# A change to a kernel

A Trainium2 kernel in raw Bass. Each change is traced through the code before it is run; then its result is given, and at the end why.

## The inputs

The reference program's inputs, by name, type and shape:

~~~text
x: float32 [512, 768]
src: int32 [8704]
dst: int32 [8704]
edge_type_3: int32 [8704]
edge_type_4: int32 [8704]
L0_gnn_W1: float32 [768, 6144]
L0_gnn_a_src1: float32 [8, 768]
L0_gnn_a_dst1: float32 [8, 768]
L0_gnn_b1: float32 [6144]
L0_gnn_W2: float32 [6144, 768]
L0_gnn_a_src2: float32 [1, 768]
L0_gnn_a_dst2: float32 [1, 768]
L0_gnn_b2: float32 [768]
L1_gnn_W1: float32 [3, 768, 768]
L1_gnn_q1: float32 [768, 4]
L1_gnn_k1: float32 [768, 4]
L1_gnn_b1: float32 [768]
L1_gnn_W2: float32 [3, 768, 768]
L1_gnn_q2: float32 [768, 1]
L1_gnn_k2: float32 [768, 1]
L1_gnn_b2: float32 [768]
L2_gnn_W1: float32 [4, 768, 768]
L2_gnn_root1: float32 [768, 768]
L2_gnn_b1: float32 [768]
L2_gnn_W2: float32 [4, 768, 768]
L2_gnn_root2: float32 [768, 768]
L2_gnn_b2: float32 [768]
L2_gnn_W3: float32 [4, 768, 768]
L2_gnn_root3: float32 [768, 768]
L2_gnn_b3: float32 [768]
L3_gnn_W1: float32 [768, 768]
L3_gnn_b1: float32 [768]
L3_gnn_W2: float32 [768, 768]
L3_gnn_b2: float32 [768]
~~~

## The kernel

This version passes the check below. Parts that the changes do not touch are left out, as marked.

~~~python
from contextlib import ExitStack
import concourse.bass as bass
import numpy as np
from concourse import mybir
F32 = mybir.dt.float32
F32R = mybir.dt.float32r
BF16 = mybir.dt.bfloat16
F16 = mybir.dt.float16
I16 = mybir.dt.int16
I32 = mybir.dt.int32
ALU = mybir.AluOpType
ACT = mybir.ActivationFunctionType
P = 128
N = 512
D = 768
E = 8704
NB = N // P
KB = D // P
HW = D // 2
HEADS0 = 8
HEADS1 = 4
REL3 = 3
REL4 = 4
CH = E // P
# ... lines 25 to 33 left out
def early_loads(nc, ctx):
    early = ctx.enter_context(nc.sbuf_tensor("early", [P, NB * D + 8 * HW], F32))
# ... lines 36 to 41 left out
    wkq = ctx.enter_context(nc.sbuf_tensor("wkq", [P, KB, 2, 3 * 8], F32R))
    kq_cols = ctx.enter_context(nc.sbuf_tensor("kq_cols", [P, KB, 8], F32))
    hidden_bias = ctx.enter_context(nc.sbuf_tensor("hidden_bias", [P, 3, KB], F32))
    ident = ctx.enter_context(nc.sbuf_tensor("ident", [P, P], F32))
    return {"early": (early, raw_in, res_in), "stores": (stored, last_stored), "counted": counted, "total_stored": total_stored, "ident": ident, "wkq": wkq, "kq_cols": kq_cols, "hidden_bias": hidden_bias}
def split_early(early):
    acc = early[:, 0:NB * D].rearrange("p (m f) -> p m f", m=NB)
# ... lines 49 to 71 left out
def count_and_weigh(nc, shared, x, weights, attn1, bias_rows, counts, masks, flag):
    edges, wkq, hidden_bias = shared["edges"], shared["wkq"], shared["hidden_bias"]
    with ExitStack() as ctx:
        def sb(name, shape, dt):
            return ctx.enter_context(nc.sbuf_tensor(name, shape, dt))
        def sem(name):
            return ctx.enter_context(nc.semaphore(name))
# ... lines 79 to 84 left out
        with nc.sbuf_tensor("chunk_hot", [P, CH, CW], F16) as chunk_hot:
# ... lines 86 to 100 left out
        slot_of = sb("slot_of", [P, CH, 2], F16)
# ... lines 102 to 111 left out
        with nc.sbuf_tensor("slot_hot", [P, CH, P], F16) as slot_hot:
# ... lines 113 to 117 left out
        with nc.sbuf_tensor("fields_hot", [P, CH, 2, CW], F16) as fields_hot:
# ... lines 119 to 133 left out
        with nc.sbuf_tensor("past", [1, BUCKETS - 1, CW], F32) as past:
# ... lines 135 to 144 left out
        ps = ctx.enter_context(nc.psum_tensor("count_ps", [P, 8, N], F32))
# ... lines 146 to 197 left out
        def _(sp):
# ... lines 199 to 209 left out
            acc, w_raw, _ = split_early(early)
# ... lines 211 to 248 left out
        def _(act):
            def copy(dst, src):
                return nc.scalar.activation(dst, src, ACT.Copy)
# ... lines 252 to 266 left out
            for i in range(CHUNKS // 5 + 1):
# ... lines 268 to 272 left out
                if i >= 1:
                    act.wait_ge(squared, i)
                    nc.scalar.activation(dst_hot[:, 5 * i - 1], square[:, (i - 1) % 2], ACT.Relu, bias=1.0, scale=-1.0).then_inc(fifth_ready, 1)
# ... lines 276 to 280 left out
        def _(dve):
# ... lines 282 to 307 left out
            nc.vector.scalar_tensor_tensor(dst_field[:], edge_f[:, 3].unsqueeze(2).to_broadcast([P, CH, 2]), 512.0,
                                           edge_f[:, 1].unsqueeze(2).to_broadcast([P, CH, 2]), ALU.mult, ALU.add).then_inc(setup, 1)
# ... lines 310 to 358 left out
            nc.vector.tensor_tensor(wkq[:, :, 1, 0:8], ps[:, 4, 0:8 * KB].rearrange("p (k v) -> p k v", k=KB),
                                    wkq[:, :, 0, 0:8].bitcast(F32), ALU.subtract).then_inc(wkq_lo, 1)
# ... lines 361 to 418 left out
        def _(pe):
            half = BUCKETS // 2 * CH
            pe.wait_ge(bucket_ready, 1)
            for a in range(2):
                nc.tensor.matmul(ps[:, a, 0:half], before_h[:], in_bucket[:, 4 * a:4 * (a + 1)], start=True, stop=False,
                                 skip_group_check=True)
# ... lines 425 to 463 left out
            def route(i):
                pe.wait_ge(route_ready, i + 1)
                for c in range(i * CH // ROUTE_PIECES, (i + 1) * CH // ROUTE_PIECES):
                    mm = nc.tensor.matmul(sorted_fields, slot_hot[:, c], fields_hot[:, c], start=(c == 0), stop=(c == CH - 1),
                                          skip_group_check=True)
# ... lines 469 to 485 left out
            def count_round(turn, keys, keys_ready, with_dst):
                for c in range(CHUNKS):
# ... lines 488 to 493 left out
                    mm = nc.tensor.matmul(ps[:, bass.ds(bank_of(c, turn), 1)], keys[:, c], dst_hot[:, c], start=False, stop=c == CHUNKS - 1,
                                          skip_group_check=True)
# ... lines 496 to 541 left out
def graph_layers(nc, shared, x, weights, attn0, attn1, attn2, bias_cols, bias_rows, counts, masks, flag, kept, out):
    PASSES = 2 * WEIGHT_BLOCKS
    count_and_weigh(nc, shared, x, weights, attn1, bias_rows, counts, masks, flag)
    wkq, hidden_bias = shared["wkq"], shared["hidden_bias"]
    with ExitStack() as ctx:
        def sb(name, shape, dt):
            return ctx.enter_context(nc.sbuf_tensor(name, shape, dt))
        def sem(name):
            return ctx.enter_context(nc.semaphore(name))
        with nc.sbuf_tensor("last_raw", [P, WT_PIECES, 2, HW], F32) as last_raw:
            pass
        cols_x = sb("cols_x", [P, 2, KB, N], F32R)
        with nc.sbuf_tensor("second_resid", [P, 2, KB * N], F32) as second_resid:
            pass
        wide = [sb("wide0", [P, 2, KB * N], F32R)]
        with nc.sbuf_tensor("first_resid", [P, 2, KB * N], F32) as first_resid:
            pass
        wide += [sb("wide1", [P, 2, KB * N], F32R)]
        with nc.sbuf_tensor("mask_rows", [P, REL3, NB, N], BF16) as mask_rows:
            pass
        wide += [sb("wide2", [P, 2, KB * N], F32R)]
        with nc.sbuf_tensor("fourth_parts", [P, 4, NB, N], I16) as fourth_parts:
# ... lines 564 to 567 left out
        w_pair = sb("w_pair", [P, 2, 2, KB, HW], F32R)
# ... lines 569 to 571 left out
        acc, w_raw, hv = split_early(early)
# ... lines 573 to 579 left out
        alpha = sb("alpha", [P, N], F32R)
        ident = shared["ident"]
# ... lines 582 to 600 left out
        stat = sb("stat", [P, NB, 2], F32)
        sd = sb("sd", [P, 2, NB], F32)
# ... lines 603 to 638 left out
        ps = ctx.enter_context(nc.psum_tensor("ps", [P, 8, N], F32))
# ... lines 640 to 647 left out
        w_low = sem("w_low")
        prod_done = sem("prod_done")
        tile_copied = sem("tile_copied")
# ... lines 651 to 677 left out
        alpha_done = sem("alpha_done")
        alpha_hi = sem("alpha_hi")
        alpha_lo = sem("alpha_lo")
# ... lines 681 to 691 left out
        wkq_ready = sem("wkq_ready")
        p_used = sem("p_used")
        row_done = sem("row_done")
        row_read = sem("row_read")
        turn_done = sem("turn_done")
        turn_hi = sem("turn_hi")
        turn_lo = sem("turn_lo")
# ... lines 699 to 712 left out
        cols_scaled = sem("cols_scaled")
        back_done = sem("back_done")
        back_hi = sem("back_hi")
        back_lo = sem("back_lo")
# ... lines 717 to 722 stand in the diff
        vec_in = sem("vec_in")
        cnt_in = sem("cnt_in")
        mask_in = sem("mask_in")
        b_in = sem("b_in")
# ... lines 727 to 742 left out
        def _(sp):
            def load_pass(j):
                for p in range(3):
                    sp.wait_ge(w_low, j * 3 + (p - 2))
# ... lines 747 to 769 left out
            sp.wait_ge(turn_done, KB)
# ... lines 771 to 784 left out
            sp.wait_ge(prod_done, 4 * 26)
# ... lines 786 to 791 left out
        def _(pool):
            def low_of(dst, whole, high):
                return nc.gpsimd.tensor_tensor(dst, whole, high.bitcast(F32), ALU.subtract)
            def weights_low(slot, count):
                for p in range(3):
                    pool.wait_ge(w_high, count + (p + 1))
                    whole = w_raw[:, p]
                    low_of(w_pair[:, slot, 1, 2 * p, :], whole[:, 0], w_pair[:, slot, 0, 2 * p, :])
                    low_of(w_pair[:, slot, 1, 2 * p + 1, :], whole[:, 1], w_pair[:, slot, 0, 2 * p + 1, :]).then_inc(w_low, 1)
# ... lines 801 to 811 left out
            def relation_low(first_tile, first_pass, ahead=None):
                for r in range(REL3):
                    for u in range(8):
# ... lines 815 to 818 left out
                        pool.wait_ge(tile_copied, first_tile + 8 * r + u + 1)
# ... lines 820 to 828 left out
            for i, (h, s, c) in enumerate(items):
# ... lines 830 to 834 left out
                if c is None:
                    low_of(prob[:, 1, s % 4, :], y_ring1[i % 3], prob[:, 0, s % 4, :]).then_inc(x_lo, 1)
                    if (h, s) == (HEADS1 - 1, REL3 * NB - 1):
                        weights_low(1, 3 * 39)
                        pool.wait_ge(w_low, 3 * 40)
                else:
                    f, part = PIECES[2 * h + c]
                    low_of(cols_x[part, 1, f, :], y_ring1[i % 3][part], cols_x[part, 0, f, :]).then_inc(x_lo, 1)
# ... lines 843 to 848 left out
            for i in range(8):
                m, part = i // 2, slice(i % 2 * HW, (i % 2 + 1) * HW)
                pool.wait_ge(acc_scaled, i + 1)
                nc.gpsimd.tensor_tensor(acc[:, m, part], acc[:, m, part], resid1[:, m, part], ALU.add).then_inc(resid_added, 1)
# ... lines 853 to 856 left out
        def _(pe):
            def product(j, m, left, free, value, turned=None, ready=None):
                if free is not None:
                    pe.wait_ge(free, value)
                for k in range(KB):
                    if turned is not None and m == 0:
                        pe.wait_ge(turn_lo, turned + k + 1)
                    if ready is not None:
                        pe.wait_ge(ready[0], ready[1] + k + 1)
                    if m == 0 and k % 2 == 0:
                        pe.wait_ge(w_low, j * 3 + (k // 2 + 1))
                    for a, b in ((0, 0), (0, 1), (1, 0)):
                        mm = nc.tensor.matmul(ps[:, m, 0:HW], left[:, a, k, m * P:(m + 1) * P], w_pair[:, slot_of[0], b, k, :],
                                              start=(k == 0 and a + b == 0), stop=(k == KB - 1 and a == 1))
                mm.then_inc(prod_done, 1)
            slot_of = [0]
            def turn_small(table, width):
                for m in range(NB):
                    mm = nc.tensor.transpose(ps[0:width, 6, m * P:(m + 1) * P], table[:, m, :], ident[:])
                mm.then_inc(misc_done, 1)
            def turn_source():
                for m in range(NB):
                    mm = nc.tensor.transpose(ps[0:2, 6, m * P:(m + 1) * P], kc[:, 0, m, :], ident[:])
                mm.then_inc(misc_done, 1)
            def spread_source():
                nc.tensor.matmul(ps[:, 7, :], pick[:, 0:1].to_broadcast([P, P]), alpha[:], start=True, stop=True).then_inc(misc_done, 1)
# ... lines 883 to 897 stand in the diff
            turn(0, free=(last_read, middle_read))
            def turn_weights(g, base=0):
                if g >= 2:
                    pe.wait_ge(wt_copied, base + g - 1)
                for unit in range(2 * g, 2 * g + 2):
# ... lines 903 to 906 left out
                    for a in range(2):
                        column = (unit % 2) * 2 * P + a * P
                        mm = nc.tensor.transpose(ps[:, 4 + g % 2, column:column + P], raw[:, a, ft * P:(ft + 1) * P], ident[:])
# ... lines 910 to 998 left out
            def out_by_chunk(x_head, j, behind):
                for m in range(NB):
                    pe.wait_ge(acc_added, x_head * 8 + (4 + m + 1))
                for k in range(KB):
                    pe.wait_ge(x_lo, x_head * 10 + (4 + k + 1))
                    if k % 2 == 0:
                        pe.wait_ge(w_low, j * 3 + (k // 2 + 1))
                    for m in range(NB):
# ... lines 1007 to 1009 left out
                        if k == KB - 1:
                            mm.then_inc(prod_done, 1)
# ... lines 1012 to 1017 left out
            def eighth_head(h, j):
# ... lines 1019 to 1025 left out
                def turned():
# ... lines 1027 to 1053 left out
            nc.tensor.transpose(ps[0:1, 6, 0:P], most[:], ident[:]).then_inc(most_turned, 1)
# ... lines 1055 to 1098 left out
            def row_sums(source, weights_of, x_base, first_sem, first_value, units, small=(), dotted=None, late=None):
# ... lines 1100 to 1119 left out
                for m in range(NB):
                    pe.wait_ge(row_read, units + m)
# ... lines 1122 to 1129 left out
            def block_sums(source, weights_of, x_base, banks, side, before_tile, small=()):
                for i in range(side):
                    before_tile(i)
                for s in range(NB):
                    pe.wait_ge(x_lo, x_base + s + 1)
                    for m in range(NB):
                        for a in range(2):
                            mm = nc.tensor.matmul(ps[:, 5, 2 * m:2 * m + 2], weights_of[:, a, s, m * P:(m + 1) * P], ones[:, 0:2],
                                                  start=(s + m + a == 0), stop=(s + a == NB), skip_group_check=True)
                    if s == NB - 1:
                        mm.then_inc(misc_done, 1)
                    for i in range(side):
                        m, n = i // 2, i % 2
                        for a, b in ((0, 0), (0, 1), (1, 0)):
                            mm = nc.tensor.matmul(ps[:, banks[i], 0:HW], weights_of[:, a, s, m * P:(m + 1) * P],
                                                  source[:, b, s, n * HW:(n + 1) * HW],
                                                  start=(s + a + b == 0), stop=(s == NB - 1 and a == 1), skip_group_check=True)
# ... lines 1147 to 1159 left out
            def attention_tile(i):
                if i < 2:
                    pe.wait_ge(acc_added, 69 + FIRST_BANK[i])
                elif i == 4:
                    pe.wait_ge(wk_hi, 2)
                elif i >= 6:
# ... lines 1166 to 1172 stand in the diff
                    turn_source()
# ... lines 1174 to 1187 stand in the diff
                                          start=True, stop=True)
                mm.then_inc(alpha_cols, 1)
            def spread_relation(i):
                r, h = i // HEADS1, i % HEADS1
                if i >= 2:
                    pe.wait_ge(max_done, 9 + i - 1)
                v = 8 * r + h
                nc.tensor.matmul(ps[:, (7, 4)[i % 2], :], sel[0:112, v:v + 1].to_broadcast([112, P]), alpha[0:112, :],
                                 start=True, stop=True).then_inc(spread_done, 1)
            def turn_all_uv():
                pe.wait_ge(uv_ready, 10)
                for m in range(NB):
                    mm = nc.tensor.transpose(ps[0:48, 6, m * P:(m + 1) * P], uvc[:, 48 * m:48 * (m + 1)], ident[:])
                mm.then_inc(misc_done, 24)
            def spread_one(g, w):
                v = 2 * g + w
                return nc.tensor.matmul(ps[:, 6 + g % 2, :], sel[:, v:v + 1].to_broadcast([P, P]), alpha[:],
                                        start=True, stop=True)
            def spread_v(g):
                if g >= 2:
                    pe.wait_ge(x_pre, tile_at((g - 2) // REL3, (g - 2) % REL3 * NB + NB - 1) + 1)
                spread_one(g, 1).then_inc(v_done, 1)
            def spread_u(g):
                pe.wait_ge(vb_ready, 10 + g)
                spread_one(g, 0).then_inc(u_done, 1)
            for r in range(REL3):
# ... lines 1214 to 1233 stand in the diff
                        pe.wait_ge(q_ready, 30)
                        spread_v(0)
                    elif t == 18:
                        spread_u(0)
                        spread_v(1)
                    elif t == 19:
                        spread_u(1)
            pe.wait_ge(tile_copied, 86)
            rounds = REL3 * HEADS1
            for g in range(rounds):
                h, r = g // REL3, g % REL3
# ... lines 1245 to 1250 left out
                elif h == 1 and r == 0:
                    pe.wait_ge(tile_copied, 88)
                for s in range(NB):
                    if s == 1 and g + 2 < rounds:
                        spread_v(g + 2)
                    elif s == 2 and g + 2 < rounds:
                        spread_u(g + 2)
                    pe.wait_ge(x_lo, tile_at(h, r * NB + s) + 1)
                    begin, end = r == 0 and s == 0, r == REL3 - 1 and s == NB - 1
# ... lines 1260 to 1267 left out
            def first_product(j, tiles, chunks):
                for m in tiles:
                    for k in chunks:
                        if m == 0 and k % 2 == 0:
                            pe.wait_ge(w_low, j * 3 + (k // 2 + 1))
# ... lines 1273 to 1275 left out
                    if chunks[-1] == KB - 1:
                        mm.then_inc(prod_done, 1)
# ... lines 1278 to 1325 left out
            def third_tile(i):
                if i == 0:
                    pe.wait_ge(row_read, 20)
                elif 3 <= i < 7:
                    pe.wait_ge(row_read, 18 + i)
                elif i == 7:
                    pe.wait_ge(row_read, 24 + 1)
            block_sums(rows[2], prob, 148, LAST_BANK, LAST_SIDE, third_tile)
            def turn_back(ready, count):
                pe.wait_ge(ready, count + 1)
# ... lines 1336 to 1364 left out
            def source_sums(number, cnt, split, banks):
# ... lines 1366 to 1373 left out
                for f in range(KB):
                    bank = ps[:, banks[f], :]
                    with pe.If(many > 0):
                        for s in range(NB):
                            for a in range(2):
                                nc.tensor.matmul(bank, rows[0][:, a, s, f * P:(f + 1) * P], prob[:, 1, s, :],
                                                 start=False, stop=False, skip_group_check=True)
                    nc.tensor.matmul(bank, rows[0][:, 1, NB - 1, f * P:(f + 1) * P], prob[:, 0, NB - 1, :],
                                     start=False, stop=True, skip_group_check=True).then_inc(edge_done, 1)
# ... lines 1383 to 1390 left out
            def layer_product(j, left, added, turned=None, ready=None):
                for u in range(8):
                    n, m = u // 4, u % 4
                    slot_of[0] = n
                    product(j + n, m, left, acc_added, added + 4 * n - 4 + m + 1, turned=turned if u == 0 else None,
                            ready=ready if u == 0 else None)
            def column_product(j, left, begin, end, turned=None, back=None, ready=None, meanwhile={}):
                for f in range(KB):
                    n, part = f // 3, slice(f % 3 * P, (f % 3 + 1) * P)
                    for k in range(KB):
                        if turned is not None and f == 0:
                            pe.wait_ge(turn_lo, turned + k + 1)
                        if ready is not None and f == 0:
                            pe.wait_ge(y_lo, ready + k + 1)
                        if f % 3 == 0 and k % 2 == 0:
                            pe.wait_ge(w_low, (j + n) * 3 + (k // 2 + 1))
                        for a, b in ((0, 0), (0, 1), (1, 0)):
                            mm = nc.tensor.matmul(ps[:, SUM_BANK[f], :], w_pair[:, n, b, k, part], left[:, a, k, :],
                                                  start=(begin and k + a + b == 0), stop=(end and k == KB - 1 and a == 1),
                                                  skip_group_check=True)
                    mm.then_inc(prod_done, 2 if f % 3 == 2 else 1)
                    if back is not None and f >= 1:
                        turn_back(back[0], back[1] + f - 1)
                    if f in meanwhile:
                        meanwhile[f]()
# ... lines 1416 to 1422 stand in the diff
            def first_degrees():
                degrees(0, True)
            def first_sums():
                pe.wait_ge(rows_split, NB * 2)
                edge_sums(0, 1)
            column_product(44, cols_x, True, False, KB * 2, meanwhile={2: first_degrees, 3: first_sums, 4: lambda: next_degrees(0)})
            for layer in range(3):
                for r in range(REL4):
# ... lines 1431 to 1434 left out
                    if r == 0:
                        left, turned = cols_x, KB * (2 + layer)
                    else:
                        pe.wait_ge(y_lo, KB * (4 * layer + r))
                        left, turned = cols_y[(r - 1) % 2], None
                    if layer < 2:
                        more = {KB - 2: lambda: next_degrees(r)} if layer == 0 and r + 1 < REL4 else {}
                        column_product(j, left, r == 0, False, turned, meanwhile=more)
                    else:
                        layer_product(j, left, added, turned)
# ... lines 1445 to 1461 left out
        def _(act):
            def copy(dst, src):
                return nc.scalar.activation(dst, src, ACT.Copy)
            def split_high(j, slot, wait=True):
                for p in range(3):
                    act.wait_ge(raw_in[p], j * 16 + 16)
                    if p == 0 and wait:
                        act.wait_ge(prod_done, j * 4 - 4)
                    copy(w_pair[:, slot, 0, 2 * p:2 * p + 2, :], w_raw[:, p]).then_inc(w_high, 1)
            def copy_tile(j, m, n, q, dst, first=False, lows=None, dots_done=None, direct=False):
                act.wait_ge(prod_done, j * 4 + (m + 1))
                if not first and not direct:
                    act.wait_ge(rows_ready, q - 1 if dots_done is None else dots_done)
# ... lines 1475 to 1478 left out
                copy(dst[:, 0, m, n * HW:(n + 1) * HW], ps[:, m, 0:HW]).then_inc(tile_copied, 1)
            def copy_rows(count, width, bank=6):
                act.wait_ge(misc_done, count)
                copy(q_rows[0:width, :], ps[0:width, bank, :]).then_inc(q_ready, 1)
            def copy_v(count):
                act.wait_ge(misc_done, count)
# ... lines 1485 to 1488 left out
            def copy_uv(count, target):
                act.wait_ge(misc_done, count)
                copy(target[0], ps[:, 7, :])
                copy(target[1], ps[:, 6, :]).then_inc(vb_ready, 1)
            def exponential(w, slot, bias):
                act.wait_ge(x_pre, w + 1)
                nc.scalar.activation(xt[:, slot], xt[:, slot], ACT.Exp, bias=bias).then_inc(x_exp, 1)
            def elu_exponential(w, slot, y, bias, part=slice(0, P)):
                act.wait_ge(x_pre, w + 1)
                nc.scalar.activation(xt[part, slot], xt[part, slot], ACT.Exp)
                nc.scalar.activation(y[part], y[part], ACT.Identity, bias=bias).then_inc(x_exp, 1)
# ... lines 1500 to 1502 left out
            def turn(count, begin=0, end=KB):
                for f in range(begin, end):
                    act.wait_ge(turn_done, count + f + 1)
                    copy(cols_x[:, 0, f, :], ps[:, 4 + f % 4, :]).then_inc(turn_hi, 1)
# ... lines 1507 to 1509 left out
            for p in range(3):
                act.wait_ge(raw_in[p], 16)
                copy(w_pair[:, 0, 0, 2 * p:2 * p + 2, :], w_raw[:, p]).then_inc(w_high, 1)
# ... lines 1513 to 1518 left out
            def head(h, parity, j_rows, j_out, with_next, with_last):
# ... lines 1520 to 1557 left out
                else:
                    split_high(j_rows + 3, 1)
                    act.wait_ge(last_stored, 16 * REL3)
# ... lines 1561 to 1564 left out
                    for a in range(2):
                        copy(wkq[:, :, a, 8 * HEAD_R:8 * (HEAD_R + 1)], late[:, :, a, :]).then_inc(wkq_ready, 1)
# ... lines 1567 to 1571 left out
            for u in range(8):
# ... lines 1573 to 1575 left out
                elif u in (4, 6):
                    act.wait_ge(mask_turned, u - 3)
                    nc.scalar.activation(first_rows(u - 4), turned_masks(u - 4), ACT.Copy, scale=-NEG, bias=NEG).then_inc(mask_act, 1)
            act.wait_ge(mask_turned, NB + 2)
            nc.scalar.activation(mask_rows[:, 2, 0:2], last_masks(0), ACT.Copy, scale=-NEG, bias=NEG).then_inc(mask_act, 1)
# ... lines 1581 to 1592 left out
            for m in range(NB):
                act.wait_ge(acc_added, 64 + NB + m + 1)
                copy(rows[0][:, 0, m, :], acc[:, m, :]).then_inc(rows_top, 1)
# ... lines 1596 to 1606 left out
                if s >= 1:
                    high(80 + s - 1, y_tiles[(s - 1) % 2], prob[:, 0, s - 1, :])
                if s == 2:
                    act.wait_ge(wk_done, 2)
                    copy(hv_rows[0:8, :], ps[0:8, 0:2, :].rearrange("p b n -> p (b n)")[:, 0:D]).then_inc(wk_hi, 1)
# ... lines 1612 to 1617 stand in the diff
            act.wait_ge(wk_turned, 2)
            last_cols = ps[:, 4, 0:8 * KB].rearrange("p (k v) -> p k v", k=KB)
            copy(wkq[:, :, 0, 8 * LAST_R:], last_cols).then_inc(wkq_ready, 1)
            act.wait_ge(b_used, B_ROW_AT[0])
# ... lines 1622 to 1627 stand in the diff
            act.wait_ge(kept_out, 16)
            act.dma_start(acc_flat[:, 2048:].bitcast(BF16).rearrange("p (m n) -> p m n", m=NB), masks[2]).then_inc(mask2_in, 16)
            items = relational_items()
            def exp_item(i):
                if i < len(items):
                    h, s, c = items[i]
                    if c is None:
# ... lines 1635 to 1638 left out
            def high_item(i):
                if i >= 1:
                    h, s, c = items[i - 1]
                    if c is None:
# ... lines 1643 to 1646 left out
                        if s % 4 == 3 and tile // 4 + 2 < REL3 * HEADS1:
                            copy_v1(tile // 4 + 2)
                        if (h, s) == (HEADS1 - 1, REL3 * NB - 1):
                            split_high(39, 1)
                    else:
                        f, part = PIECES[2 * h + c]
                        high(W_AT + i - 1, y_ring1[(i - 1) % 3], cols_x[part, 0, f, :], part)
            for r in range(REL3):
                for u in range(8):
                    n, m = u // 4, u % 4
                    t = 8 * r + u
                    if t == 7:
                        act.wait_ge(max_done, 13)
# ... lines 1660 to 1671 stand in the diff
                        copy(alpha[0:48, :], ps[0:48, 6, :]).then_inc(q_ready, 12)
                    elif t == 17 or t == 18:
                        copy_v1(t - 17)
                    elif t >= 19:
                        exp_item(t - 19)
                        high_item(t - 19)
            for i in range(5, len(items) + 1):
                result_tile = i < len(items) - 1 and items[i][2] is not None
# ... lines 1680 to 1688 left out
            act.dma_start(acc[:, 0:2], attn2.partition_broadcast(P)).then_inc(vec_in, 16)
            act.dma_start(mask[:], masks[1]).then_inc(mask_in, 16)
            for r in range(REL3):
                for u in range(8):
# ... lines 1693 to 1698 left out
                    elif r == 2 and u == 7:
# ... lines 1700 to 1715 left out
            act.wait_ge(prod_done, 4 * 44)
# ... lines 1717 to 1742 left out
            for i in range(8):
                m, part = i // 2, slice(i % 2 * HW, (i % 2 + 1) * HW)
                nc.scalar.activation(acc[:, m, part], acc[:, m, part], ACT.Copy, scale=mx1[:, 1, 0, m:m + 1]).then_inc(acc_scaled, 1)
            def source_high(m):
# ... lines 1747 to 1755 stand in the diff
            keep(1)
            load_count(1, counts[1])
            def edge_high(number, dst):
                for f in range(KB):
# ... lines 1760 to 1762 left out
            def rows_back(count):
                f = count % KB
                act.wait_ge(back_done, count + 1)
                copy(rows[0][:, 0, :, f * P:(f + 1) * P], ps[:, SUM_BANK[f], :].rearrange("p (m n) -> p m n", m=NB)).then_inc(back_hi, 1)
            def finish_columns(i, j, next_weights, keep_columns):
                for f in range(KB + 1):
                    if f < KB:
                        act.wait_ge(prod_done, 4 * j + (f + 1 + (f + 1) // 3))
                        bias = hidden_bias[:, i, f:f + 1]
                        if keep_columns:
                            nc.scalar.activation(cols_x[:, 0, f, :], ps[:, SUM_BANK[f], :], ACT.Relu, bias=bias).then_inc(turn_hi, 1)
                        nc.scalar.activation(cols[:, f, :], ps[:, SUM_BANK[f], :], ACT.Relu, bias=bias).then_inc(cols_done, 1)
# ... lines 1775 to 1779 left out
            for layer in range(3):
# ... lines 1781 to 1784 left out
                for r in range(REL4):
# ... lines 1786 to 1789 left out
                    elif layer == 2:
# ... lines 1791 to 1810 left out
            for m in range(NB):
                block_root(2, m)
                act.wait_ge(acc_ready, 2 * NB + m + 1)
                nc.scalar.activation(rows[0][:, 0, m, :], acc[:, m, :], ACT.Copy, scale=zc[:, 1, m:m + 1]).then_inc(rows_high, 1)
# ... lines 1815 to 1823 left out
            for m in range(NB):
                block_root(3, m)
                act.wait_ge(acc_ready, 3 * NB + m + 1)
                act.dma_start(out[:, m], acc[:, m, :]).then_inc(out_done, 16)
            act.wait_ge(out_done, 16 * NB)
        @block.vector
        def _(dve):
# ... lines 1831 to 1838 left out
            def sub(dst, a, b):
                return nc.vector.tensor_tensor(dst, a, b, ALU.subtract)
            def add(dst, a, b):
                return nc.vector.tensor_tensor(dst, a, b, ALU.add)
            def copy(dst, src):
                return nc.vector.tensor_copy(dst, src)
# ... lines 1845 to 1847 left out
            def f32(ap):
                return ap.bitcast(F32)
            def turn(count, begin=0, end=KB):
                for f in range(begin, end):
                    dve.wait_ge(turn_hi, count + f + 1)
                    sub(cols_x[:, 1, f, :], ps[:, 4 + f % 4, :], f32(cols_x[:, 0, f, :])).then_inc(turn_lo, 1)
            def split_tile(q, m, n, dst, dots, dotted=None, direct=False):
                dve.wait_ge(tile_copied, q + 1)
# ... lines 1856 to 1871 left out
            def source_columns(term, scaled=None, h=0):
# ... lines 1873 to 1878 left out
                sub(low_part, term, high).then_inc(kc_ready, 1)
# ... lines 1880 to 1909 left out
            def weigh(w, slot, y, count, before=None):
# ... lines 1911 to 1913 left out
                nc.vector.scalar_tensor_tensor(y, xt[:, slot], 1.0, count, ALU.min, ALU.mult).then_inc(x_mid, 1)
            def low(w, y, dst, high, part=slice(0, P)):
                dve.wait_ge(x_hi, w + 1)
                sub(dst, y[part], f32(high)).then_inc(x_lo, 1)
            def elu_start(read, slot, y, bank, bias, before, part=slice(0, P)):
                dve.wait_ge(x_lo, before)
                nc.vector.tensor_tensor(y[part], bank[part], r_den[part], ALU.mult).then_inc(agg_read, 1)
                dve.wait_ge(agg_read, read + 1)
                nc.vector.tensor_scalar(xt[part, slot], y[part], bias, 0.0, ALU.add, ALU.min).then_inc(x_pre, 1)
# ... lines 1923 to 1961 left out
            def product_tile(j, u, into_first=False):
                n, m = u // 4, u % 4
                part = slice(n * HW, (n + 1) * HW)
                dve.wait_ge(prod_done, j * 4 + (u + 1))
                if into_first:
                    copy(acc[:, m, part], ps[:, m, 0:HW]).then_inc(acc_added, 1)
                else:
                    add(acc[:, m, part], acc[:, m, part], ps[:, m, 0:HW]).then_inc(acc_added, 1)
# ... lines 1970 to 1991 left out
            def head(h, parity, j_rows, j_out, with_next, with_last):
# ... lines 1993 to 2025 left out
                if not with_last:
                    dve.wait_ge(wk_hi, 1)
                    sub(wk_row[:, 1, :], ps[0:8, 0:2, :].rearrange("p b n -> p (b n)")[:, 0:D], f32(wk_row[:, 0, :])).then_inc(wk_lo, 1)
                    nc.vector.memset(acc, 0.0).then_inc(acc_added, 8)
# ... lines 2030 to 2041 left out
            def fourth_count():
                dve.wait_ge(fourth_in, 48)
                sub(parts4[:, 0], count16[0], parts4[:, 0]).then_inc(fourth_part, 1)
                for i in range(2):
                    dve.wait_ge(fourth_part, i + 1)
                    sub(parts4[:, 0], parts4[:, 0], parts4[:, 1 + i]).then_inc(fourth_done if i else fourth_part, 1)
            dve.wait_ge(vec_in, 16)
            for u in range(8):
                rows_tile(0, 0, u)
                if u in (5, 7):
                    dve.wait_ge(mask_turned, u - 3)
                    nc.vector.tensor_scalar(first_rows(u - 4), turned_masks(u - 4), 1.0, -NEG,
                                            ALU.subtract, ALU.mult).then_inc(mask_dve, 1)
# ... lines 2055 to 2057 left out
            nc.vector.tensor_scalar(mask_rows[:, 2, 2:4], last_masks(1), 1.0, -NEG, ALU.subtract, ALU.mult).then_inc(mask_dve, 1)
# ... lines 2059 to 2096 left out
            def rows_rest(m):
                dve.wait_ge(rows_top, m + 1)
                sub(rows[0][:, 1, m, :], acc[:, m, :], f32(rows[0][:, 0, m, :])).then_inc(rows_split, 1)
# ... lines 2100 to 2115 left out
            def add_bias_to_residual(layer, target=resid, bias=b_row):
                dve.wait_ge(res_in, 16 * (2 + layer))
                dve.wait_ge(b_in, 16 * B_ROW_AT[layer])
                for m in range(NB):
                    ins = add(target[:, m, :], target[:, m, :], bias)
                    ins.then_inc(b_used, 1) if m == NB - 1 else mark(ins)
                dve.wait_ge(b_used, B_ROW_AT[layer])
            def invert_denominators(reads):
                dve.wait_ge(den_read, reads)
# ... lines 2125 to 2128 left out
            def count_low(number):
                dve.wait_ge(cnt_hi, number)
                sub(prob[:, 1], cnt16, f32(prob[:, 0])).then_inc(cnt_lo, 1)
            def count_sum(i):
                add(r_den[:], cnt16[:, 0, :], cnt16[:, 1, :]).then_inc(deg_sum, 1)
                for s in range(2, NB):
                    dve.wait_ge(deg_sum, 3 * i + s - 1)
                    add(r_den[:], r_den[:], cnt16[:, s, :]).then_inc(deg_sum, 1)
            def block_norm(layer, tile, after=None, order=None):
                def finish(m):
# ... lines 2139 to 2144 stand in the diff
                    n, m = u // 4, u % 4
                    if n == 1 and m >= 1:
                        finish(m - 1)
                    tile(u)
                    mark(nc.vector.bn_stats(bn[:, m, n], acc[:, m, n * HW:(n + 1) * HW]))
                    if n == 1:
                        wait_steps()
                        mark(nc.vector.bn_aggr(stat[:, m, :], bn[:, m].rearrange("p n s -> p (n s)")))
                        wait_steps()
                        nc.vector.tensor_scalar(stat[:, m, 1:2], stat[:, m, 1:2], EPS_NORM, None, ALU.add).then_inc(var_ready, 1)
                        if after is not None and m >= 1:
                            after(m - 1)
                finish(NB - 1)
                if after is not None:
                    after(NB - 1)
            def attention_rows(u):
                n, m = u // 4, u % 4
                part = slice(n * HW, (n + 1) * HW)
                i = 2 * m + n
                dve.wait_ge(row_done, i + 1)
                nc.vector.scalar_tensor_tensor(acc[:, m, part], ps[:, FIRST_BANK[i], 0:HW], zc[:, 1, m:m + 1], resid0[:, m, part],
                                               ALU.mult, ALU.add).then_inc(row_read, 1)
                dve.wait_ge(row_read, i + 1)
            def relation_rows(u):
# ... lines 2169 to 2173 left out
                nc.vector.scalar_tensor_tensor(acc[:, m, part], ps[:, LAST_BANK[i], 0:HW], zc[:, 1, m:m + 1], acc[:, m, part],
                                               ALU.mult, ALU.add).then_inc(row_read, 1)
                dve.wait_ge(row_read, 24 + i + 1)
            add_bias_to_residual(0, resid0, b_row0)
            dve.wait_ge(x_lo, 84)
            dve.wait_ge(wkq_ready, 3)
            sub(wkq[:, :, 1, 8 * LAST_R:], ps[:, 4, 0:8 * KB].rearrange("p (k v) -> p k v", k=KB),
                f32(wkq[:, :, 0, 8 * LAST_R:])).then_inc(wkq_ready, 1)
            read_denominators(45, True)
            invert_denominators(1)
            block_norm(0, attention_rows, order=BLOCK_ORDER)
            dve.wait_ge(acc_ready, NB)
            turn(KB)
            def relation_uv(heads):
# ... lines 2188 to 2196 left out
                for r in range(REL3):
                    ins = u_and_v(target[:, r], mx1[:, 0, span], uv1[:, 0, r, span], uv1[:, 1, r, span],
                                  [uv_parts[:, r, w, a, span] for w in range(2) for a in range(2)])
                    ins.then_inc(uv_ready, 1) if r == REL3 - 1 else mark(ins)
            def scale_sources(r, heads):
                span = slice(0, heads)
# ... lines 2203 to 2209 stand in the diff
                    dve.wait_ge(mask2_in, 16)
                else:
                    dve.wait_ge(mask_in, 32 + 8 * r)
                maxima(i + 1, mx1[:, r, h], 10 + i, 84, bank=(7, 4)[i % 2], spread=spread_done, mask=mask2 if r == 1 else mask)
                if i == 0:
                    dve.wait_ge(alpha_cols, 1)
                    by_side = ps[:, 5, 0:24 * NB].rearrange("p (m r s h) -> p s r h m", m=NB, r=REL3, s=2)
# ... lines 2217 to 2219 left out
                    for s, by in enumerate((1.0 - SLOPE, SLOPE)):
                        mark(nc.vector.tensor_scalar(ks1[:, s], al1[:, 0], by, None, ALU.mult))
            relation_uv(HEADS1)
# ... lines 2223 to 2227 left out
            def start(i):
                h, s, c = items[i]
                if c is None:
                    g = REL3 * h + s // 4
# ... lines 2232 to 2236 left out
                else:
                    if c == 0 and h == HEADS1 - 1:
# ... lines 2239 to 2260 left out
            def product_dots(r, u):
                n, m = u // 4, u % 4
                part = slice(n * HW, (n + 1) * HW)
                dve.wait_ge(tile_copied, 88 + 8 * r + u + 1)
# ... lines 2265 to 2292 left out
            def read_rows(r, units):
                for u in units:
# ... lines 2295 to 2298 left out
                    if r == 0:
                        copy(acc[:, m, part], bank).then_inc(row_read, 1)
                    else:
                        add(acc[:, m, part], acc[:, m, part], bank).then_inc(row_read, 1)
# ... lines 2303 to 2331 left out
            sub(mx1[:, 1, 0], mx1[:, 1, 0], mx[:]).then_inc(fade_in, 1)
            relation_parts(2, mx[:]).then_inc(uv_ready, 1)
            read_denominators(83, False)
            dve.wait_ge(row_read, 16)
# ... lines 2336 to 2339 left out
            dve.wait_ge(row_read, 24)
# ... lines 2341 to 2346 left out
            nc.vector.tensor_tensor(mx1[:, 1, 0], mx1[:, 1, 0], zc[:, 1], ALU.mult).then_inc(fade_scaled, 1)
            block_norm(1, relation_rows, order=BLOCK_ORDER)
            turn(KB * 2)
            for m in range(NB):
                dve.wait_ge(rows_high, m + 1)
                sub(rows[0][:, 1, m, :], acc[:, m, :], f32(rows[0][:, 0, m, :])).then_inc(rows_split, 1)
            count_low(1)
            count_sum(0)
            def edge_tiles(number, scale, dst, banks=(4, 5) * 3):
                for f in range(KB + 1):
                    t = number * KB + f
                    if f < KB:
# ... lines 2359 to 2361 left out
                        nc.vector.tensor_tensor(xt[:, f % 2], ps[:, banks[f], :], scale, ALU.mult).then_inc(y_done, 1)
                    if f >= 1:
                        dve.wait_ge(y_hi, t)
                        sub(dst[:, 1, f - 1, :], xt[:, (f - 1) % 2], f32(dst[:, 0, f - 1, :])).then_inc(y_lo, 1)
            def rows_back(count):
                f = count % KB
                dve.wait_ge(back_hi, count + 1)
# ... lines 2369 to 2371 left out
            def finish_columns(i, keep_columns):
                for f in range(KB + 1):
                    if f < KB:
                        dve.wait_ge(cols_done, KB * i + f + 1)
                        if keep_columns:
                            sub(cols_x[:, 1, f, :], cols[:, f, :], f32(cols_x[:, 0, f, :])).then_inc(turn_lo, 1)
                        else:
                            nc.vector.tensor_tensor(cols[:, f, :], cols[:, f, :], v_bc[:], ALU.mult).then_inc(cols_scaled, 1)
# ... lines 2380 to 2426 left out
            def scaled_rest(m):
                dve.wait_ge(rows_high, NB + m + 1)
                nc.vector.scalar_tensor_tensor(rows[0][:, 1, m, :], acc[:, m, :], zc[:, 1, m:m + 1], f32(rows[0][:, 0, m, :]),
                                               ALU.mult, ALU.subtract).then_inc(rows_split, 1)
# ... lines 2431 to 2433 left out
            def gcn_tile(u, onto):
                n, m = u // 4, u % 4
                part = slice(n * HW, (n + 1) * HW)
                dve.wait_ge(prod_done, 76 * 4 + (u + 1))
                add(acc[:, m, part], ps[:, m, 0:HW], onto[:, m, part]).then_inc(acc_added, 1)
# ... lines 2439 to 2486 left out
~~~

## The check

Each version is built for the chip and then run in the instruction-level simulator with its race detector on. The run must end, and the outputs must be finite and agree with the reference within bounds. A version can fail by a data race, a semaphore race, a deadlock, NaN or inf, wrong values, a read of memory that it has not written, or a refusal by the build. The simulator fills memory that was never written with NaN and refuses most reads of bytes that still belong to an earlier tile.

## Change 1, to the kernel above

~~~diff
--- before.py
+++ after.py
@@ -717,6 +717,7 @@
         var_ready = sem("var_ready")
         sd_ready = sem("sd_ready")
         acc_ready = sem("acc_ready")
+        norm_terms = sem("norm_terms")
         rows_high = sem("rows_high")
         rows_top = sem("rows_top")
         step = sem("step")
@@ -883,15 +884,26 @@
             def spread_uv():
                 nc.tensor.matmul(ps[:, 7, :], pick[:, 0:1].to_broadcast([P, P]), alpha[:], start=True, stop=True)
                 nc.tensor.matmul(ps[:, 6, :], pick[:, 1:2].to_broadcast([P, P]), alpha[:], start=True, stop=True).then_inc(misc_done, 1)
-            def turn(count, ready=None, free=None):
+            def turn_blocks(count, ready, reads):
+                pe.wait_ge(row_read, reads)
+                for m in range(NB):
+                    pe.wait_ge(acc_ready, ready + m + 1)
+                    for f in range(4):
+                        mm = nc.tensor.transpose(ps[:, 4 + f, m * P:(m + 1) * P], acc[:, m, f * P:(f + 1) * P], ident[:])
+                        if m == NB - 1:
+                            mm.then_inc(turn_done, 1)
+                for f in range(4, KB):
+                    pe.wait_ge(turn_lo, count + f - 3)
+                    for m in range(NB):
+                        mm = nc.tensor.transpose(ps[:, f, m * P:(m + 1) * P], acc[:, m, f * P:(f + 1) * P], ident[:])
+                    mm.then_inc(turn_done, 1)
+            def turn(count, free):
                 for f in range(KB):
-                    if free is not None and f < 4:
+                    if f < 4:
                         pe.wait_ge(free[f // 2], f % 2 + 1)
-                    if f >= 4:
+                    else:
                         pe.wait_ge(turn_lo, count + f - 3)
                     for m in range(NB):
-                        if f == 0 and ready is not None:
-                            pe.wait_ge(acc_ready, ready + m + 1)
                         mm = nc.tensor.transpose(ps[:, 4 + f % 4, m * P:(m + 1) * P], acc[:, m, f * P:(f + 1) * P], ident[:])
                     mm.then_inc(turn_done, 1)
             pe.wait_ge(res_in, 16)
@@ -1166,7 +1178,7 @@
                     pe.wait_ge(row_read, i - 6 + 1)
             pe.wait_ge(rows_split, NB)
             block_sums(rows[0], prob, 80, FIRST_BANK, FIRST_SIDE, attention_tile, {2: turn_last_weights})
-            turn(KB, ready=0)
+            turn_blocks(KB, 0, 4)
             def max_round(kc_count, q_count, part):
                 if part == 0:
                     pe.wait_ge(kc_ready, kc_count)
@@ -1174,14 +1186,31 @@
                 else:
                     pe.wait_ge(q_ready, q_count)
                     spread_source()
-            def attention_rows():
-                pe.wait_ge(wkq_ready, 4)
+            def first_tiles():
+                slot_of[0] = 0
                 for k in range(KB):
-                    nc.tensor.matmul(ps[0:48, 6, :], wkq[:, k, :, :].rearrange("p a v -> p (a v)"), cols_x[:, 0, k, :],
-                                     start=(k == 0), stop=(k == KB - 1), skip_group_check=True)
-                    mm = nc.tensor.matmul(ps[0:24, 6, :], wkq[:, k, 0, :], cols_x[:, 1, k, :],
-                                          start=False, stop=(k == KB - 1), skip_group_check=True)
-                mm.then_inc(alpha_done, 1)
+                    pe.wait_ge(turn_lo, KB + k + 1)
+                    attention_rows(k)
+                    if k % 2 == 0:
+                        pe.wait_ge(w_low, 32 * 3 + (k // 2 + 1))
+                    for m in range(2):
+                        if k == 0:
+                            pe.wait_ge(row_read, 4 + m + 1)
+                        for a, b in ((0, 0), (0, 1), (1, 0)):
+                            mm = nc.tensor.matmul(ps[:, m, 0:HW], cols_x[:, a, k, m * P:(m + 1) * P], w_pair[:, 0, b, k, :],
+                                                  start=(k == 0 and a + b == 0), stop=(k == KB - 1 and a == 1), skip_group_check=True)
+                        if k == KB - 1:
+                            mm.then_inc(prod_done, 1)
+            def attention_rows(k):
+                if k == 0:
+                    pe.wait_ge(wkq_ready, 4)
+                    pe.wait_ge(row_read, 8)
+                nc.tensor.matmul(ps[0:48, 3, :], wkq[:, k, :, :].rearrange("p a v -> p (a v)"), cols_x[:, 0, k, :],
+                                 start=(k == 0), stop=(k == KB - 1), skip_group_check=True)
+                mm = nc.tensor.matmul(ps[0:24, 3, :], wkq[:, k, 0, :], cols_x[:, 1, k, :],
+                                      start=False, stop=(k == KB - 1), skip_group_check=True)
+                if k == KB - 1:
+                    mm.then_inc(alpha_done, 1)
             def attention_columns():
                 for m in range(NB):
                     mm = nc.tensor.matmul(ps[:, 5, 24 * m:24 * (m + 1)], alpha[0:112, m * P:(m + 1) * P], sel[0:112, :],
@@ -1214,20 +1243,20 @@
                 for u in range(8):
                     n, m = u // 4, u % 4
                     slot_of[0] = n
-                    if r == 0 and n == 0:
-                        product(32, m, cols_x, row_read, 4 + m + 1, turned=KB)
-                    else:
-                        product(32 + 2 * r + n, m, cols_x, tile_copied, 64 + 8 * r + 4 * n - 4 + m + 1)
                     t = 8 * r + u
                     if t == 0:
-                        attention_rows()
-                    elif t == 1:
+                        first_tiles()
+                    elif 2 <= t < NB:
+                        product(32, m, cols_x, row_read, 4 + m + 1)
+                    elif t >= NB:
+                        product(32 + 2 * r + n, m, cols_x, tile_copied, 64 + 8 * r + 4 * n - 4 + m + 1)
+                    if t == 2:
                         pe.wait_ge(alpha_lo, 1)
                         spread_relation(0)
                         attention_columns()
                         spread_relation(1)
-                    elif t < REL3 * HEADS1:
-                        spread_relation(t)
+                    elif 3 <= t <= REL3 * HEADS1:
+                        spread_relation(t - 1)
                     elif t == 16:
                         turn_all_uv()
                     elif t == 17:
@@ -1416,7 +1445,7 @@
             added = 72
             pe.wait_ge(row_read, 32)
             pe.wait_ge(den_read, 4)
-            turn(KB * 2, ready=NB)
+            turn_blocks(KB * 2, NB, 24 + 6)
             def next_degrees(r):
                 pe.wait_ge(y_done, KB * (r + 1))
                 degrees(r + 1, True)
@@ -1612,6 +1641,10 @@
             def block_root(layer, m):
                 act.wait_ge(var_ready, NB * layer + m + 1)
                 nc.scalar.activation(sd[:, 0, m:m + 1], stat[:, m, 1:2], ACT.Sqrt).then_inc(sd_ready, 1)
+            def normalise(layer, m):
+                act.wait_ge(norm_terms, (NB - 1) * layer + m + 1)
+                nc.scalar.activation(acc[:, m, :], acc[:, m, :], ACT.Identity, bias=stat[:, m, 0:1],
+                                     scale=sd[:, 1, m:m + 1]).then_inc(acc_ready, 1)
             def keep(layer):
                 act.wait_ge(acc_ready, NB * (layer + 1))
                 act.dma_start(kept, acc).then_inc(kept_out, 16)
@@ -1622,6 +1655,8 @@
             split_high(33, 1)
             for m in range(NB):
                 block_root(0, m)
+                if m < NB - 1:
+                    normalise(0, m)
             act.dma_start(mask[:], masks[1]).then_inc(mask_in, 16)
             keep(0)
             turn(KB)
@@ -1660,12 +1695,12 @@
                         act.dma_start(mask[:], masks[3]).then_inc(mask_in, 16)
                         for i in range(REL3):
                             act.dma_start(count16[i], counts[SLOT3 + i]).then_inc(cnt_in, 16)
+                    if t == 0:
+                        act.wait_ge(alpha_done, 1)
+                        copy(alpha[0:48, :], ps[0:48, 3, :]).then_inc(alpha_hi, 1)
                     copy_tile(32 + 2 * r + n, m, n, 64 + t, rows[r], lows=t, dots_done=64)
                     if m == 3 and t < 23:
                         split_high(34 + 2 * r + n, n)
-                    if t == 0:
-                        act.wait_ge(alpha_done, 1)
-                        copy(alpha[0:48, :], ps[0:48, 6, :]).then_inc(alpha_hi, 1)
                     if t == 16:
                         act.wait_ge(misc_done, 69)
                         nc.scalar.activation(alpha[64:112, :], alpha[64:112, :].bitcast(F32), ACT.Copy, scale=0.0)
@@ -1747,9 +1782,10 @@
                 act.wait_ge(acc_ready, NB + m + 1)
                 copy(rows[0][:, 0, m, :], acc[:, m, :]).then_inc(rows_high, 1)
             for m in range(NB):
-                if m:
-                    source_high(m - 1)
                 block_root(1, m)
+                if m < NB - 1:
+                    normalise(1, m)
+                    source_high(m)
             turn(KB * 2)
             source_high(NB - 1)
             count_high(1)
@@ -2139,6 +2175,12 @@
                     dve.wait_ge(sd_ready, SD_BASE[layer] + m + 1)
                     mark(nc.vector.reciprocal(sd[:, 1, m:m + 1], sd[:, 0, m:m + 1]))
                     wait_steps()
+                    if layer < 2:
+                        if m < NB - 1:
+                            nc.vector.scalar_tensor_tensor(stat[:, m, 0:1], stat[:, m, 0:1], -1.0, sd[:, 1, m:m + 1],
+                                                           ALU.mult, ALU.mult).then_inc(norm_terms, 1)
+                            return
+                        dve.wait_ge(acc_ready, NB * layer + m)
                     nc.vector.tensor_scalar(acc[:, m, :], acc[:, m, :], stat[:, m, 0:1], sd[:, 1, m:m + 1],
                                             ALU.subtract, ALU.mult).then_inc(acc_ready, 1)
                 for u in order or range(8):
@@ -2203,7 +2245,7 @@
                 for i, by in enumerate((1.0 - SLOPE, SLOPE)):
                     nc.vector.tensor_scalar(ks1[:, i, r, span], al1[:, 0, r, span], by, None, ALU.mult)
             dve.wait_ge(alpha_hi, 1)
-            sub(alpha[64:112, :], ps[0:48, 6, :], f32(alpha[0:48, :])).then_inc(alpha_lo, 1)
+            sub(alpha[64:112, :], ps[0:48, 3, :], f32(alpha[0:48, :])).then_inc(alpha_lo, 1)
             for i in range(REL3 * HEADS1):
                 r, h = i // HEADS1, i % HEADS1
                 if r == 1:
~~~

### Trace

1. Hunks in order.
 - New semaphore `norm_terms`.
 - PE: `turn_blocks` is added (banks 4 to 7, waits on `row_read` and `acc_ready`). `turn` loses `ready`.
 - The two later `turn` calls become `turn_blocks(KB, 0, 4)` and `turn_blocks(KB * 2, NB, 24 + 6)`.
 - `attention_rows` takes `k` and moves from bank 6 to bank 3. `first_tiles` interleaves it with product tiles 0 and 1 of pass 32.
 - The relation loop shifts `spread_relation` by one trip.
 - ACT: `normalise` is added for m = 0..2 in layers 0 and 1. The alpha copy moves before `copy_tile` and reads bank 3. `source_high` is reordered.
 - DVE: `finish` writes -mean/sd into `stat[:, m, 0:1]`, and only m = 3 is normalised there. The alpha `sub` reads bank 3.

2. Which banks hold the first attention tiles? `FIRST_BANK` is not printed, but waits constrain it. `product(32, m)` waits `row_read` 4+m+1 and writes bank m, so tiles 4..7 sit in banks 0..3. `attention_tile` for i = 6, 7 waits `row_read` 1, 2, so tiles 0, 1 share banks 2, 3, which agrees with `69 + FIRST_BANK[i]` giving 71 and 72. `i == 4` waits `wk_hi` 2, the reader of banks 0 and 1, as expected. Tiles 2 and 3 are left for the upper banks.

3. Does `row_read >= 4` free banks 4..7 for the early transposes? Tiles 2, 3 are read at counts 3, 4. Bank 5 holds the denominators, read by `read_denominators(45, True)` ahead of `block_norm(0, ...)`, with `invert_denominators(1)` waiting on `den_read`. Bank 4 holds `last_cols`: ACT copies it, DVE subtracts it, both ahead of `block_norm`. Tiles 4..7 that DVE still reads are in banks 0..3, so no bank is shared with the running transposes.

4. Second call: reads = 30, but the printed `pe.wait_ge(row_read, 32)` and `pe.wait_ge(den_read, 4)` stand just before it. Every relation tile is read by then, whatever `LAST_BANK` is.

5. `turn_blocks` counts: at m = 3, f = 0..3 give `turn_done` +1 each; f = 4, 5 go to banks 4, 5, identical to `4 + f % 4`. They wait `turn_lo` KB+1 and KB+2, which DVE raises after ACT and DVE have read those banks. Six increments in f order match ACT's `turn(KB)`. Transposes into other columns of a bank do not disturb data, since nothing accumulates there.

6. `acc_ready` now has two writers. Can a count be met by the wrong increment? Layer 0: ACT gives 1, 2, 3; DVE executes `dve.wait_ge(acc_ready, NB * layer + m)`, 3, before its own fourth. Layer 1: ACT's fifth follows `keep(0)`, which waits 4; DVE waits 7 before the eighth. From layer 2 on, the `layer < 2` branch is skipped and DVE alone increments after 8. Every increment is ordered.

7. Can ACT and DVE block each other? `block_root(0, 0)` needs `var_ready` 1, raised at the second half of block 0. `normalise(0, 0)` needs `norm_terms` 1, raised by `finish(0)`, called at n = 1, m = 1 before that tile. `finish(0)` needs only the square root already issued. `var_ready` 2 comes after. For m = 3 ACT takes the root and leaves; DVE's `finish(3)` waits `acc_ready` 3. No cycle. PE's remaining attention tiles need `row_read`, not ACT's normalised blocks.

8. Values: scale = 1/sd, bias = -mean/sd, so Identity gives (x - mean)/sd, as the page's `func(scale * in + bias)` has it. m = 3 still reads the raw mean because the overwrite returns earlier for m < 3 and indexes its own column. `wait_steps()` stands between the reciprocal and the new instruction, so the same-engine read-after-write is guarded; this matters, since the Trainium skill says a DRAIN does not make it safe.

9. Hazards on `acc[:, m]`: the row tiles are followed by `dve.wait_ge(row_read, ...)`, and `bn_stats` is marked and waited before `norm_terms`. ACT's in-place write is therefore after both. `stat` and `sd` are rewritten in layer 1 only after `acc_ready` reached 4. The `norm_terms` count is (NB-1)*layer+m+1: 1..3, then 4..6, matching DVE.

10. `keep(layer)` waits 4*(layer+1), which includes ACT's three completions, so the DMA sees the rows. The later `mask2` DMA into `acc_flat[:, 2048:]` follows ACT's `turn(KB)`, which waits the last `turn_done`, so the transposes have read `acc`.

11. Bank 3: `attention_rows(0)` waits `row_read` 8, freeing tile 7. Does `product(32, 3)` overwrite alpha sums before they are read? At t = 2 PE runs `product(32, 2)` into bank 2 and then `pe.wait_ge(alpha_lo, 1)`, raised by the DVE `sub` that follows ACT's copy. Only at t = 3 is bank 3 written. Between `alpha_done` and that wait PE writes banks 0, 1, 2; closed by the `alpha_lo` wait.

12. Accumulation: three groups open at once, in banks 0, 1 and 3. `first_mm` clears a single bank, so they do not disturb one another. In bank 3 the start write covers partitions 0..47, the second adds on 0..23.

13. `first_tiles` waits: `turn_lo` KB+k+1 for each k, `w_low` 97..99 at even k, `row_read` 5 and 6 (already 8). `prod_done` becomes 129 and 130, then t = 2, 3 give 131, 132, so `split_high(34, 0)`'s wait of 132 still fits. m = 2, 3 need no weight wait since PE already passed `w_low` 99.

14. ACT at t = 0 waits `alpha_done`, raised in trip k = 5 before the tile increments, then `copy_tile` waits 129. Had the copy stayed second it would also finish; either order advances.

15. Spread indices: t = 2 issues 0 and 1; t = 3..12 issue 2..11, all twelve. Bank 7 and 4 were last read by `turn_lo`, which PE waited in full. Bank 5 for `attention_columns` likewise. ACT's t = 7 wait on `max_done` 13 needs spread 3, now at t = 4; PE reaches t = 4 with `tile_copied` 65, ACT's first copy. Spread 8 comes at t = 9, where PE needs `tile_copied` 70, the copy of t = 5. `mask_in` 48 for i >= 8 is issued at ACT's t = 7, not held by PE past t = 7. At t = 16 the other branches are unchanged.

16. ACT layer 1: `normalise(1, m)`, then `source_high(m)` waits its own 5, 6, 7; `source_high(3)` after `turn(KB * 2)` waits 8. DVE's `turn` precedes its `rows_high` waits, so the order agrees.

17. Builder checks: one more semaphore; the total cannot be counted from the printed lines. `bias` and `scale` as [P, 1] operands are legal, and `skip_group_check` is on the interleaved groups. Hidden callers of the old `turn(ready=...)` cannot be seen.

18. No fault follows from the printed lines. The riskiest access is the alpha data in bank 3 ahead of `product(32, 3)`, closed by `pe.wait_ge(alpha_lo, 1)`; next is the shared `acc_ready`, closed by DVE's wait on `NB * layer + m`. The remaining doubt is in unseen constants. The forecast is that the version should pass.

Verdict before the run: it passes the check (chance of passing: 88 in 100).

### Result

The version passed the check. It also gave the right result on a Trainium2 chip.

## Why change 1 passed

A near version failed with a data race:

~~~text
PsumBankConflict: PSUM bank conflict (core 0): PE WRITE(ps) and the earlier Activation READ(ps) both use PSUM bank 6, partitions 0-31, and nothing orders them: the earlier instruction is Activation instruction #522 and engine PE is only synchronized with Activation instructions through #521.
Prior Instruction I-14739 : ACT Activation wait:S[turn_done]>=9 out=[dt.float32r@cols_x_set+1024:[[6144, 128], [1, 512]]] in=[dt.float32@ps_set+3072:[[4096, 128], [1, 512]], 0, 1, 0] func=ActivationFunctionType.Copy  update:S[turn_hi]++1
[cut]
~~~

From that version to this one:

~~~diff
--- before.py
+++ after.py
@@ -1205,7 +1205,8 @@
                 if k == 0:
                     pe.wait_ge(wkq_ready, 4)
-                nc.tensor.matmul(ps[0:48, 6, :], wkq[:, k, :, :].rearrange("p a v -> p (a v)"), cols_x[:, 0, k, :],
+                    pe.wait_ge(row_read, 8)
+                nc.tensor.matmul(ps[0:48, 3, :], wkq[:, k, :, :].rearrange("p a v -> p (a v)"), cols_x[:, 0, k, :],
                                  start=(k == 0), stop=(k == KB - 1), skip_group_check=True)
-                mm = nc.tensor.matmul(ps[0:24, 6, :], wkq[:, k, 0, :], cols_x[:, 1, k, :],
+                mm = nc.tensor.matmul(ps[0:24, 3, :], wkq[:, k, 0, :], cols_x[:, 1, k, :],
                                       start=False, stop=(k == KB - 1), skip_group_check=True)
                 if k == KB - 1:
@@ -1697,5 +1698,5 @@
                     if t == 0:
                         act.wait_ge(alpha_done, 1)
-                        copy(alpha[0:48, :], ps[0:48, 6, :]).then_inc(alpha_hi, 1)
+                        copy(alpha[0:48, :], ps[0:48, 3, :]).then_inc(alpha_hi, 1)
                     copy_tile(32 + 2 * r + n, m, n, 64 + t, rows[r], lows=t, dots_done=64)
                     if m == 3 and t < 23:
@@ -2245,5 +2246,5 @@
                     nc.vector.tensor_scalar(ks1[:, i, r, span], al1[:, 0, r, span], by, None, ALU.mult)
             dve.wait_ge(alpha_hi, 1)
-            sub(alpha[64:112, :], ps[0:48, 6, :], f32(alpha[0:48, :])).then_inc(alpha_lo, 1)
+            sub(alpha[64:112, :], ps[0:48, 3, :], f32(alpha[0:48, :])).then_inc(alpha_lo, 1)
             for i in range(REL3 * HEADS1):
                 r, h = i // HEADS1, i % HEADS1
~~~

The fragile place is the first attention matmul. `first_tiles` waits only `pe.wait_ge(turn_lo, KB + k + 1)`, which is 7 at k = 0. The last transposes in `turn_blocks` have already waited `turn_lo` 7 and 8. PE is therefore ordered only after the readers of f = 0 and 1 (banks 4 and 5).

The near version wrote bank 6 there. Bank 6 holds f = 2, which ACT copies at `turn_done` 9 (`S[turn_done]>=9`, offset 3072 = 6 × 512) and which needs `turn_lo` 9 to be free. The message says so: PE is synchronized through #521, and the reader is #522. The old code was safe because `product(32, 0, ..., turned=KB)` waited all six chunks before `attention_rows()`.

This version writes `ps[0:48, 3, :]` after `pe.wait_ge(row_read, 8)`. `product(32, 3)` uses the same count for bank 3, so it covers the last row tile there. The ACT and DVE readers moved to bank 3 too. The next writer, `product(32, 3)`, comes after `pe.wait_ge(alpha_lo, 1)`.

The deciding rule comes from the message and the PSUM page: two engines' accesses to one bank and quadrant must be ordered. The near version was not run on a chip as far as shown.

The trace in hindsight. The forecast was right. Step 11 decided it: "`attention_rows(0)` waits `row_read` 8, freeing tile 7", then `alpha_lo` before `product(32, 3)`. It did not test why bank 6 had to be left: at k = 0 only `turn_lo` 8 is passed, while bank 6 needs 9. Steps 2 and 3 rested on the unprinted `FIRST_BANK` for tiles 2 and 3, and step 7 on `BLOCK_ORDER`; the pass shows no conflict or deadlock from them in the simulator. It also settles the semaphore-total and hidden-caller doubts of step 17. The correct chip result is a separate run.

To carry over. When one wait for a whole product is split into per-chunk waits, check each other matmul that relied on the full wait: which bank it writes, and whether the first chunk's count covers that bank's last reader.
